# A change to a kernel

A Trainium2 kernel in raw Bass. Each change is traced through the code before it is run; then its result is given, and at the end why.

## The inputs

From the reference program:

~~~python
kernel_name = 'mk_xattn_ffn_d1_seqx_r4_d0751e'
_drawn_inputs = setup_inputs
def setup_inputs(seed: int=0):
    np.random.seed(seed)
    _w = jnp.asarray
    def _rec_inputs():
        import jax
        import jax.numpy as jnp
        _rk = jax.random.key(seed)
        x = -0.000125 + 0.9999 * jax.random.normal(jax.random.fold_in(_rk, 1), (16, 256, 256), jnp.float32)
        _lenS = 256 - jax.random.randint(jax.random.fold_in(_rk, 7), (16,), 0, max(1, 256 // 4) + 1, jnp.int32)
        _lenS2 = 256 - jax.random.randint(jax.random.fold_in(_rk, 8), (16,), 0, max(1, 256 // 4) + 1, jnp.int32)
        _ctx_1024P = jax.random.normal(jax.random.fold_in(_rk, 11), (16, 16, 256), jnp.float32)
        _ctx_1024c = jax.random.dirichlet(jax.random.fold_in(_rk, 511), 0.3 * jnp.ones((16,), jnp.float32), (16, 256))
        _ctx_1024t = jnp.einsum('bsk,bkd->bsd', _ctx_1024c, _ctx_1024P)
        _ctx_1024t = _ctx_1024t * jax.lax.rsqrt(jnp.mean(jnp.square(_ctx_1024t)) + 1e-12) * 0.953939
        ctx_1024 = -1.52775e-05 + 0.999936 * (_ctx_1024t + 0.3 * jax.random.normal(jax.random.fold_in(_rk, 611), (16, 256, 256), jnp.float32))
        return (x, ctx_1024)
    x, ctx_1024 = _rec_inputs()
    def _L0_xattn_setup():
        import jax, jax.numpy as jnp
        import numpy as np
        import math
        NHEADS = 16
        CAUSAL = True
        NEG_INF = -1e+18
        key = jax.random.key(seed)
        kq, kk, kv = jax.random.split(key, 3)
        B, S, D = (4, 2048, 256)
        q = jax.random.normal(kq, (B, S, D), dtype=jnp.float32)
        k = jax.random.normal(kk, (B, S, D), dtype=jnp.float32)
        v = jax.random.normal(kv, (B, S, D), dtype=jnp.float32)
        return {'q': q, 'k': k, 'v': v}
    _L0_xattn_all = _L0_xattn_setup()
    _L0_xattn_in = {k: v for k, v in _L0_xattn_all.items() if k in ()}
    del _L0_xattn_all
    def _L0_ffn_setup():
        import jax, jax.numpy as jnp
        import numpy as np
        B, S, D, H, E = (4, 512, 256, 1024, 8)
        key = jax.random.key(seed)
        ks = jax.random.split(key, 8)
        s_d = 1.0 / np.sqrt(D)
        s_h = 1.0 / np.sqrt(H)
        return {'x': jax.random.normal(ks[0], (B, S, D), dtype=jnp.float32), 'gate_w': jax.random.uniform(ks[1], (E, D), jnp.float32, -s_d, s_d), 'gate_b': jax.random.uniform(ks[2], (E,), jnp.float32, -s_d, s_d), 'w1': jax.random.uniform(ks[3], (E, H, D), jnp.float32, -s_d, s_d), 'b1': jax.random.uniform(ks[4], (E, H), jnp.float32, -s_d, s_d), 'w2': jax.random.uniform(ks[5], (E, D, H), jnp.float32, -s_h, s_h), 'b2': jax.random.uniform(ks[6], (E, D), jnp.float32, -s_h, s_h)}
    _L0_ffn_all = _L0_ffn_setup()
    _L0_ffn_in = {k: v for k, v in _L0_ffn_all.items() if k in ('gate_w', 'gate_b', 'w1', 'b1', 'w2', 'b2')}
    del _L0_ffn_all
    return {'x': x, 'ctx_1024': ctx_1024, 'L0_ffn_gate_w': _L0_ffn_in['gate_w'], 'L0_ffn_gate_b': _L0_ffn_in['gate_b'], 'L0_ffn_w1': _L0_ffn_in['w1'], 'L0_ffn_b1': _L0_ffn_in['b1'], 'L0_ffn_w2': _L0_ffn_in['w2'], 'L0_ffn_b2': _L0_ffn_in['b2']}
def setup_inputs(seed=0):
    import zlib
    import numpy as np
    out = dict(_drawn_inputs(seed))
    spreads = {}
    factors = {'L0_ffn_b1': 5.159, 'L0_ffn_b2': 4.053}
    for name, (base, spread) in spreads.items():
        noise = np.random.default_rng([zlib.crc32(name.encode()), seed]).standard_normal(out[name].shape)
        drawn = base * np.exp(spread * noise) if base else spread * noise
        out[name] = jnp.asarray(drawn.astype(out[name].dtype))
    for name, factor in factors.items():
        out[name] = (out[name] * factor).astype(out[name].dtype)
    return out
~~~

## The kernel

This version passes the check below.

~~~python
from contextlib import ExitStack
import numpy as np
import concourse.bass as bass
from concourse import mybir
F32 = mybir.dt.float32
F16 = mybir.dt.float16
BF16 = mybir.dt.bfloat16
I32 = mybir.dt.int32
ALU = mybir.AluOpType
ACT = mybir.ActivationFunctionType
AX_X = mybir.AxisListType.X
P = 128
HEADS = 16
EPS = 1e-5
MASKED = -4e18
W_SCALE = 64.0
G = 2
SKIPPED_ROW = 1 << 20
class Mark:
    def __init__(self, sem, value, at):
        self.sem, self.value, self.at = sem, value, at
class Queue:
    def __init__(self, sem):
        self.sem, self.steps, self.count, self.free = sem, [], 0, 0.0
    def run(self, engine):
        waited = {}
        for marks, issue, sem, inc in self.steps:
            for m in marks:
                if waited.get(m.sem, 0) < m.value:
                    engine.wait_ge(m.sem, m.value)
                    waited[m.sem] = m.value
            issue(engine).then_inc(sem, inc)
class Op:
    def __init__(self, queue, waits, issue, us, name=None, dma=None, kbytes=0):
        self.queue, self.waits, self.issue, self.us, self.name = queue, waits, issue, us, name
        self.dma, self.kbytes = dma, kbytes
class Order:
    WAKE = 0.13
    def __init__(self):
        self.marks, self.dma_free = {}, 0.0
    def start(self, op):
        at = op.queue.free
        for w in op.waits:
            if w is None:
                continue
            if not isinstance(w, Mark):
                if w[1] < 0:
                    continue
                if w not in self.marks:
                    return None
                w = self.marks[w]
            at = max(at, w.at + self.WAKE)
        return at
    def commit(self, op, at):
        marks = [w if isinstance(w, Mark) else self.marks[w] for w in op.waits
                 if w is not None and (isinstance(w, Mark) or w[1] >= 0)]
        q = op.queue
        q.free = at + op.us
        if op.dma:
            sem, value = op.dma
            q.steps.append((marks, op.issue, sem, 16))
            self.dma_free = max(self.dma_free, q.free + 0.8) + op.kbytes / 350.0
            m = Mark(sem, value, self.dma_free + 1.7)
        else:
            q.count += 1
            q.steps.append((marks, op.issue, q.sem, 1))
            m = Mark(q.sem, q.count, q.free)
        if op.name:
            self.marks[op.name] = m
        return m
    def merge(self, lanes):
        backs, lanes = zip(*lanes)
        wanted = [next(lane, None) for lane in lanes]
        while any(wanted):
            ready = [(self.start(op), n) for n, op in enumerate(wanted) if op is not None]
            ready = [(at + backs[n], n, at) for at, n in ready if at is not None]
            if not ready:
                raise RuntimeError(f"every lane waits: {[(n, o.name, o.waits) for n, o in enumerate(wanted) if o]}")
            _, n, at = min(ready)
            m = self.commit(wanted[n], at)
            try:
                wanted[n] = lanes[n].send(m)
            except StopIteration:
                wanted[n] = None
def xattn_moe_kernel(nc, x, ctx_in, gate_w, gate_b, w1, b1, w2, b2, out):
    T, D = x.shape
    E = gate_b.shape[1]
    H = w1.shape[2] * P // D
    HD = D // HEADS
    KD, KH = D // P, H // P
    NT = T // P
    NG = NT // G
    BANDS = HEADS // 2
    NTILES = NT + E - 1
    STRIDE = T + 2 * P
    ROW = D + 4
    HALF = 512
    SCALE = 1.0 / float(np.sqrt(HD))
    WC = H
    CHUNKS = 2 * E * KD * H // WC
    assert KD * H == KH * D
    dve_us = lambda n: 0.065 + n / 960
    act_us = lambda n: 0.21 + n / 1200
    pool_us = lambda n: 0.1 + n * 0.0021
    pe_us = lambda n: max(n, 64) / 2400 + 0.003
    pe32_us = lambda n: max(0.213, 4 * n / 2400)
    def band_size(b):
        return 2 * G * (2 * b + 2) * HD
    sorted_rows = nc.dram_tensor("sorted_rows", [E * STRIDE, ROW], F32).ap()
    BLOCKS = H // HALF + 1
    bias_rows = nc.dram_tensor("bias_rows", [E, BLOCKS * 3, HALF], BF16).ap()
    stack = ExitStack()
    with stack:
        def sb(name, shape, dt=F32):
            return stack.enter_context(nc.sbuf_tensor(name, shape, dt))
        def ps(name):
            return stack.enter_context(nc.psum_tensor(name, [P, HALF], F32))
        def sem(name):
            return stack.enter_context(nc.semaphore(name))
        ident = sb("ident", [P, P])
        minus_ident = sb("minus_ident", [P, P], F16)
        before = sb("before", [P, P], BF16)
        ones_bf = sb("ones_bf", [P, P], BF16)
        ones_row = sb("ones_row", [1, P])
        minus_half = sb("minus_half", [P, G])
        first_wins = sb("first_wins", [P, G, E])
        region = sb("region", [P, G, E])
        gate_sb = sb("gate_sb", [P, KD, E])
        gate_b_sb = sb("gate_b_sb", [1, E])
        w1_hi, w1_lo, w2_hi, w2_lo = [sb(n, [P, E * KD * H], F16) for n in ("w1_hi", "w1_lo", "w2_hi", "w2_lo")]
        XR = 4
        x_sb = sb("x_sb", [P, XR, G * D])
        c_sb = sb("c_sb", [P, 2, G * D])
        vt_sb = sb("vt_sb", [P, 2, G * D])
        q_sb = sb("q_sb", [P, G * D])
        a_sb = sb("a_sb", [P, 2, G * D])
        s_sb = sb("s_sb", [P, G * D])
        d_sb = sb("d_sb", [P, G * D])
        o_sb = sb("o_sb", [P, G * D])
        DVE_BANDS = tuple(reversed(range(BANDS - 2)))
        TOP = 4
        TQ = HEADS - TOP
        TC = TOP * G * HEADS
        PR = 2
        prod = sb("prod", [P, PR, band_size(DVE_BANDS[0])])
        pprod = sb("pprod", [P, 2, TC * HD])
        passed = sb("passed", [P, G, D], BF16)
        xstat = sb("xstat", [P, 2, 4, G])
        rowmax = sb("rowmax", [P, 2, HEADS * G])
        rowsum = sb("rowsum", [P, 2, HEADS * G])
        pay = sb("pay", [P, 2, G, ROW])
        stat1 = sb("stat1", [P, 2, 4, G])
        xn1 = sb("xn1", [P, G * D])
        route = sb("route", [P, 6, G * E])
        top = sb("top", [P, 2, G])
        onehot = sb("onehot", [P, NT, E], BF16)
        seen = sb("seen", [P, NT + 1, E], BF16)
        slot_f = sb("slot_f", [P, G])
        slot_i = sb("slot_i", [P, 2, G], I32)
        used = sb("used", [1, E])
        left = sb("left", [1, E])
        pick_hot = sb("pick_hot", [1, E])
        pick_v = sb("pick_v", [1, 4])
        plan = sb("plan", [1, NTILES], I32)
        count_i = sb("count_i", [1, E], I32)
        FR = 4
        rows = sb("rows", [P, FR, ROW])
        brow = sb("brow", [BLOCKS * 3, 2, HALF], BF16)
        block_sum = sb("block_sum", [BLOCKS * 3, BLOCKS, P], BF16)
        xn2 = sb("xn2", [P, D])
        xt_hi = sb("xt_hi", [P, D], F16)
        xt_lo = sb("xt_lo", [P, D], F16)
        h_parts = sb("h_parts", [P, 2 * 2 * H], F16)
        h_hi = [h_parts[:, n * 2 * H:n * 2 * H + H] for n in range(2)]
        h_lo = [h_parts[:, n * 2 * H + H:(n + 1) * 2 * H] for n in range(2)]
        w_in = [h_parts[:, n * 2 * WC:(n + 1) * 2 * WC].bitcast(F32) for n in range(2)]
        q_ps, a_ps, r_ps, m_ps, h0_ps, h1_ps, y_bank, top_ps = [ps(n) for n in
            ("q_ps", "a_ps", "r_ps", "m_ps", "h0_ps", "h1_ps", "y_ps", "top_ps")]
        h_ps = (h0_ps, h1_ps)
        xt2_ps, y_ps = m_ps[:, 0:D], y_bank[:, 0:D]
        LG = r_ps[:, 0:G * E]
        RK = r_ps[:, G * E:2 * G * E]
        CN = r_ps[:, 2 * G * E:2 * G * E + E]
        pe, act, dve, pool, sp = [Queue(sem(n)) for n in ("s_pe", "s_act", "s_dve", "s_pool", "s_sp")]
        s_x = [sem(f"s_x{n}") for n in range(XR)]
        s_c = [sem(f"s_c{n}") for n in range(2)]
        s_w = [sem(f"s_w{n}") for n in range(2)]
        s_gate, s_bias_in, s_bias_out, s_fill = [sem(n) for n in ("s_gate", "s_bias_in", "s_bias_out", "s_fill")]
        s_scatter = [sem(f"s_scatter{n}") for n in range(2)]
        s_rows = [sem(f"s_rows{n}") for n in range(FR)]
        s_brow = [sem(f"s_brow{n}") for n in range(2)]
        s_out = [sem(f"s_out{n}") for n in range(FR)]
        x_v = x.rearrange("(i p g) d -> i p (g d)", p=P, g=G)
        c_v = ctx_in.rearrange("(i p g) d -> i p (g d)", p=P, g=G)
        KB_GROUP = P * G * D * 4 / 1024
        def load_x():
            for i in range(NG):
                r = i % XR
                yield Op(sp, [("x1", i - XR)], lambda e, i=i, r=r: e.dma_start(x_sb[:, r, :], x_v[i]),
                         0.5, ("x", i), (s_x[r], 16 * (i // XR + 1)), KB_GROUP)
        def load_context():
            for i in range(NG):
                c = i % 2
                yield Op(sp, [("qk", i - 2), ("qk_pool", i - 2), ("vt", i - 2)],
                         lambda e, i=i, c=c: e.dma_start(c_sb[:, c, :], c_v[i]),
                         0.5, ("c", i), (s_c[c], 16 * (i // 2 + 1)), KB_GROUP)
        def weights():
            def load(n):
                src = (w1, w2)[n % 2].rearrange("p e w -> p (e w)")[:, n // 2 * WC:(n // 2 + 1) * WC]
                return Op(sp, [("weight_lo", n - 2, WC // HALF - 1)], lambda e: e.dma_start(w_in[n % 2], src),
                          0.5, ("weight_in", n), (s_w[n % 2], 16 * (n // 2 + 1)), P * WC * 4 / 1024)
            yield load(0)
            yield load(1)
            for n in range(CHUNKS):
                at = n // 2 * WC
                hi, lo = ((w1_hi, w1_lo), (w2_hi, w2_lo))[n % 2]
                high = yield Op(act, [("weight_in", n)], lambda e, n=n, hi=hi, at=at: e.activation(
                    hi[:, at:at + WC], w_in[n % 2], ACT.Copy, scale=W_SCALE), act_us(WC))
                if n % 2:
                    yield Op(dve, [high], lambda e, n=n, hi=hi, lo=lo, at=at: e.scalar_tensor_tensor(
                        out=lo[:, at:at + WC], in0=w_in[n % 2], scalar=W_SCALE, in1=hi[:, at:at + WC],
                        op0=ALU.mult, op1=ALU.subtract), dve_us(WC), ("weight_lo", n, WC // HALF - 1))
                    if n + 2 < CHUNKS:
                        yield load(n + 2)
                    continue
                for c in range(WC // HALF):
                    cols = slice(at + c * HALF, at + (c + 1) * HALF)
                    yield Op(pe, [("weight_in", n), ("weight_lo", n - 2, c), ("ident", 0)],
                             lambda e, n=n, c=c: e.matmul(
                                 h_ps[c][:], ident[:], w_in[n % 2][:, c * HALF:(c + 1) * HALF],
                                 start=True, stop=False), pe32_us(HALF))
                    k = yield Op(pe, [high, ("minus_ident", 0)], lambda e, c=c, hi=hi, cols=cols: e.matmul(
                        h_ps[c][:], minus_ident[:], hi[:, cols], start=False, stop=True), pe_us(HALF))
                    yield Op(act, [k], lambda e, c=c, lo=lo, cols=cols: e.activation(
                        lo[:, cols], h_ps[c][:], ACT.Copy, scale=W_SCALE),
                             act_us(HALF), ("weight_lo", n, c))
                if n + 2 < CHUNKS:
                    yield load(n + 2)
            M["weights", 0] = M["weight_lo", CHUNKS - 1, WC // HALF - 1]
            M["weights", 1] = M["weight_lo", CHUNKS - 2, WC // HALF - 1]
        def small_constants():
            k = yield Op(pool, [], lambda e: e.memset(ident[:], 1.0), 0.2)
            yield Op(pool, [k], lambda e: e.affine_select(
                out=ident[:], in_=ident[:], compare_op=ALU.is_equal, fill=0.0, base=0,
                pattern=[[-1, P]], channel_multiplier=1), 0.25, ("ident", 0))
            yield Op(pool, [("ident", 0)], lambda e: e.tensor_scalar(
                minus_ident[:], ident[:], -1.0 / W_SCALE, 0.0, ALU.mult, ALU.add), 0.25, ("minus_ident", 0))
            k = yield Op(pool, [], lambda e: e.memset(ones_bf[:], 1.0), 0.2)
            yield Op(pool, [k], lambda e: e.affine_select(
                out=before[:], in_=ones_bf[:], compare_op=ALU.is_gt, fill=0.0, base=0,
                pattern=[[1, P]], channel_multiplier=-1), 0.25, ("before", 0))
            yield Op(pool, [], lambda e: e.memset(minus_half[:], -0.5), 0.1, ("minus_half", 0))
            k = yield Op(pool, [], lambda e: e.memset(block_sum[:], 1.0), 0.3)
            k = yield Op(pool, [k], lambda e: e.affine_select(
                out=block_sum[:], in_=block_sum[:], compare_op=ALU.is_ge, fill=0.0, base=0,
                pattern=[[-3, BLOCKS], [0, P]], channel_multiplier=1), 0.5)
            yield Op(pool, [k], lambda e: e.affine_select(
                out=block_sum[:], in_=block_sum[:], compare_op=ALU.is_ge, fill=0.0, base=2,
                pattern=[[3, BLOCKS], [0, P]], channel_multiplier=-1), 0.5, ("block_sum", 0))
            yield Op(dve, [], lambda e: e.memset(s_sb[:], MASKED), 0.6, ("masked", 0))
            yield Op(dve, [], lambda e: e.memset(seen[:, 0, :], 0.0), 0.1)
            yield Op(dve, [], lambda e: e.memset(ones_row[:], 1.0), 0.1)
            for n in range(E):
                yield Op(dve, [], lambda e, n=n: e.memset(first_wins[:, :, n], float(E - n)), 0.1)
                yield Op(dve, [], lambda e, n=n: e.memset(region[:, :, n], float(n * STRIDE)), 0.1)
                yield Op(dve, [], lambda e, n=n: e.memset(used[:, n:n + 1], float(E - 1 - n) / E), 0.1,
                         ("tables", 0) if n == E - 1 else None)
        BW = BLOCKS * HALF
        setup = pprod[0:E].rearrange("p a b -> p (a b)")
        bias_wide = setup[:, 0:BW]
        bias_parts = setup[:, BW:BW + 3 * BW // 2].bitcast(BF16).rearrange("p (n w) -> p n w", n=3)
        def small_inputs():
            z = yield Op(dve, [], lambda e: e.memset(bias_wide[:, H + D:], 0.0), 0.1)
            yield Op(sp, [], lambda e: e.dma_start(bias_wide[:, 0:H], b1), 0.5, None, (s_bias_in, 32), 32)
            k = yield Op(sp, [], lambda e: e.dma_start(bias_wide[:, H:H + D], b2), 0.5, None, (s_bias_in, 32), 8)
            yield Op(sp, [], lambda e: e.dma_start(gate_sb[:], gate_w), 0.5, None, (s_gate, 32), 8)
            yield Op(sp, [], lambda e: e.dma_start(gate_b_sb[:], gate_b), 0.5, ("gate", 0), (s_gate, 32), 1)
            us = dve_us(BW)
            k = yield Op(dve, [k], lambda e: e.tensor_scalar(
                bias_wide[:, 0:H], bias_wide[:, 0:H], W_SCALE, None, ALU.mult), us)
            k = yield Op(dve, [k], lambda e: e.tensor_scalar(
                bias_wide[:, H:H + D], bias_wide[:, H:H + D], W_SCALE * W_SCALE, None, ALU.mult), us)
            for n in range(3):
                k = yield Op(dve, [k], lambda e, n=n: e.tensor_copy(bias_parts[:, n, :], bias_wide), us)
                if n < 2:
                    k = yield Op(dve, [k], lambda e, n=n: e.tensor_tensor(
                        bias_wide, bias_wide, bias_parts[:, n, :], ALU.subtract), us)
            for n in range(3):
                yield Op(sp, [k], lambda e, n=n: e.dma_start(
                    bias_rows.rearrange("e (c n) w -> e c n w", n=3)[:, :, n, :],
                    bias_parts[:, n, :].rearrange("e (c w) -> e c w", c=BLOCKS)),
                         0.5, ("bias_rows", 0), (s_bias_out, 48), 8)
        def ln_stats(src, st, passed, waits):
            for g in range(G):
                k = yield Op(act, waits, lambda e, g=g: e.activation(
                    passed(g), src(g), ACT.Identity, accum_out=st[:, 0, g:g + 1]), act_us(D) + 0.09)
            k = yield Op(pool, [k], lambda e: e.tensor_scalar(
                st[:, 0, :], st[:, 0, :], -1.0 / D, 0.0, ALU.mult, ALU.add), 0.16)
            for g in range(G):
                k2 = yield Op(act, [k], lambda e, g=g: e.activation(
                    passed(g), src(g), ACT.Square, bias=st[:, 0, g:g + 1], accum_out=st[:, 1, g:g + 1]),
                    act_us(D) + 0.09)
            k = yield Op(pool, [k2], lambda e: e.tensor_scalar(
                st[:, 1, :], st[:, 1, :], 1.0 / D, EPS, ALU.mult, ALU.add), 0.16)
            return k
        def x_stats():
            for i in range(NG):
                st = xstat[:, i % 2]
                x_g = lambda g, i=i: x_sb[:, i % XR, g * D:(g + 1) * D]
                k = yield from ln_stats(x_g, st, lambda g: passed[:, g],
                                        [("x", i), ("q_psum", i - 2), ("q", i - 2), ("q_shift", i - 1)])
                k = yield Op(pool, [k, ("minus_half", 0)], lambda e, st=st: e.tensor_tensor(
                    st[:, 2, :], st[:, 1, :], minus_half[:], ALU.pow), 0.63)
                yield Op(pool, [k], lambda e, st=st: e.tensor_tensor(
                    st[:, 3, :], st[:, 0, :], st[:, 2, :], ALU.mult), 0.15, ("q_shift", i))
        def queries(dst, name, frees):
            for i in range(NG):
                st = xstat[:, i % 2]
                for g in range(G):
                    o = dst.rearrange("p (h g d) -> p g h d", h=HEADS, g=G)[:, g]
                    s = x_sb[:, i % XR, g * D:(g + 1) * D].rearrange("p (h d) -> p h d", h=HEADS)
                    yield Op(act, [("q_shift", i)] + frees(i), lambda e, g=g, o=o, s=s, st=st: e.activation(
                        o, s, ACT.Identity, scale=st[:, 2, g:g + 1], bias=st[:, 3, g:g + 1]),
                        act_us(D) + 0.1, (name, i) if g == G - 1 else None)
        def turned_values():
            for i in range(NG):
                v = c_sb[:, i % 2, :].rearrange("p (g k d) -> p g d k", g=G, k=HEADS)
                o = vt_sb[:, i % 2, :].rearrange("p (g d k) -> p g d k", g=G, k=HEADS)
                for g in range(G):
                    yield Op(act, [("c", i), ("pv", i - 2), ("pv_pool", i - 2)],
                             lambda e, g=g, o=o, v=v: e.copy(o[:, g], v[:, g]), act_us(D),
                             ("vt", i) if g == G - 1 else None)
        def qk_operands(b, q, c):
            K = 2 * b + 2
            q_ = q[:, 2 * b * G * HD:(2 * b + 2) * G * HD].rearrange("p (qg d) -> p qg d", d=HD)
            c_ = c.rearrange("p (g k d) -> p g (k d)", g=G, k=HEADS)[:, :, 0:K * HD]
            return (q_.unsqueeze(2).to_broadcast([P, 2 * G, K, HD]),
                    c_.unsqueeze(1).to_broadcast([P, 2, G, K * HD]))
        def pv_operands(b, a, v):
            K = 2 * b + 2
            a_ = a[:, 2 * b * G * HEADS:(2 * b + 2) * G * HEADS].rearrange("p (qg k) -> p qg k", k=HEADS)[:, :, 0:K]
            v_ = v.rearrange("p (gd k) -> p gd k", k=HEADS)[:, :, 0:K]
            return (a_.unsqueeze(2).to_broadcast([P, 2 * G, HD, K]),
                    v_.unsqueeze(1).to_broadcast([P, 2, G * HD, K]))
        def product(kind, i, b, dst, waits, name):
            n, K = band_size(b), 2 * b + 2
            if kind == "qk":
                in0, in1 = qk_operands(b, q_ps[:], c_sb[:, i % 2, :])
                o = dst[:, 0:n].rearrange("p (qg k d) -> p qg k d", qg=2 * G, k=K)
            else:
                in0, in1 = pv_operands(b, a_ps[:], vt_sb[:, i % 2, :])
                o = dst[:, 0:n].rearrange("p (qg d k) -> p qg d k", qg=2 * G, k=K)
            return Op(dve, waits, lambda e: e.tensor_tensor(o, in0, in1, ALU.mult), dve_us(n), name)
        def band_sum(kind, i, b, src, waits, name):
            n, K = band_size(b), 2 * b + 2
            if kind == "qk":
                o = s_sb[:, 2 * b * G * HEADS:(2 * b + 2) * G * HEADS] \
                    .rearrange("p (qg k) -> p qg k", k=HEADS)[:, :, 0:K]
                v = src[:, 0:n].rearrange("p (qg k d) -> p qg k d", k=K, d=HD)
            else:
                o = o_sb[:, 2 * b * G * HD:(2 * b + 2) * G * HD]
                v = src[:, 0:n].rearrange("p (qgd k) -> p qgd k", k=K)
            return Op(dve, waits, lambda e: e.tensor_reduce(o, v, AX_X, ALU.add), dve_us(n), name)
        def top_products():
            def one(kind, i):
                if kind == "qk":
                    ready, dst = [("q", i), ("c", i), ("bias_rows", 0)], pprod[:, 0, :]
                    fixed = q_sb[:, TQ * G * HD:].rearrange("p (q g d) -> p q g d", q=TOP, g=G)
                    moving = c_sb[:, i % 2, :].rearrange("p (g kd) -> p g kd", g=G)
                else:
                    ready, dst = [("a", i), ("vt", i), ("bias_rows", 0)], pprod[:, 1, :]
                    fixed = a_sb[:, i % 2, TQ * G * HEADS:].rearrange("p (q g k) -> p q g k", q=TOP, g=G)
                    moving = vt_sb[:, i % 2, :].rearrange("p (g dk) -> p g dk", g=G)
                o = dst.rearrange("p (qg m n) -> p qg m n", qg=TOP * G, m=HEADS)
                fixed = fixed.rearrange("p q g n -> p (q g) n").unsqueeze(2).to_broadcast([P, TOP * G, HEADS, HD])
                moving = moving.unsqueeze(1).to_broadcast([P, TOP, G, HEADS * HD])
                return Op(pool, ready + [(kind + "_top_added", i - 1)],
                          lambda e: e.tensor_tensor(o, fixed, moving, ALU.mult), pool_us(TC * HD), (kind + "_pool", i))
            yield one("qk", 0)
            for i in range(NG):
                if i + 1 < NG:
                    yield one("qk", i + 1)
                yield one("pv", i)
        def top_sums():
            def one(kind, i, bank_read):
                src = pprod[:, ("qk", "pv").index(kind), :].rearrange("p (c n) -> p c n", n=HD)
                acc = top_ps[:, ("qk", "pv").index(kind) * TC:][:, 0:TC]
                for n in range(HD):
                    yield Op(pe, [(kind + "_pool", i), bank_read, ("ident", 0)],
                             lambda e, n=n: e.matmul(acc, ident[:], src[:, :, n], start=n == 0, stop=n == HD - 1),
                             pe32_us(TC), (kind + "_top_added", i) if n == HD - 1 else None)
                free, dst = [(("minus_max", i - 1), s_sb), (("attended", i - 1), o_sb)][kind == "pv"]
                return (yield Op(act, [(kind + "_top_added", i), free, ("masked", 0)],
                                 lambda e: e.copy(dst[:, TQ * G * HEADS:], acc), act_us(TC), (kind + "_top", i)))
            k = yield from one("qk", 0, None)
            for i in range(NG):
                if i + 1 < NG:
                    k = yield from one("qk", i + 1, k)
                k = yield from one("pv", i, k)
        prod_free = [None] * PR
        prod_next = [0]
        def vector_bands(kind, i):
            if kind == "qk":
                ready, free = [("q_psum", i), ("c", i)], [("minus_max", i - 1), ("masked", 0)]
            else:
                ready, free = [("a_psum", i), ("vt", i)], [("attended", i - 1)]
            behind = None
            for b in DVE_BANDS + (None,):
                if b is not None:
                    r = prod_next[0] % PR
                    prod_next[0] += 1
                    k = yield product(kind, i, b, prod[:, r, :], ready + [prod_free[r]],
                                      (kind, i) if b == DVE_BANDS[-1] else None)
                if behind:
                    pb, pr, pk = behind
                    prod_free[pr] = yield band_sum(kind, i, pb, prod[:, pr, :], [pk] + free, (kind + "_sum", i, pb))
                behind = (b, r, k)
        def attention():
            for i in range(NG + 1):
                if i < NG:
                    yield from vector_bands("qk", i)
                    sums = [("qk_sum", i, b) for b in DVE_BANDS] + [("qk_top", i)]
                    s = s_sb[:]
                    corner = bass.AP(tensor=s.tensor, offset=s.offset + 1, ap=[
                        list(s.ap[0]), [2 * G * HEADS + 2, BANDS], [HEADS, G]])
                    k = yield Op(dve, sums, lambda e, corner=corner: e.memset(corner, MASKED), 0.08)
                    for q in range(TQ, HEADS - 2, 2):
                        late = s[:, q * G * HEADS:(q + 2) * G * HEADS] \
                            .rearrange("p (qg k) -> p qg k", k=HEADS)[:, :, q + 2:]
                        k = yield Op(dve, [("qk_top", i)], lambda e, late=late: e.memset(late, MASKED), 0.08)
                    yield Op(dve, [k, ("minus_max", i - 2)], lambda e, i=i: e.tensor_reduce(
                        rowmax[:, i % 2, :], s_sb[:].rearrange("p (qg k) -> p qg k", k=HEADS), AX_X, ALU.max),
                        dve_us(G * D), ("max", i))
                if i > 0:
                    j = i - 1
                    yield Op(dve, [("a", j), ("attended", j - 2)], lambda e, j=j: e.tensor_reduce(
                        rowsum[:, j % 2, :], a_sb[:, j % 2, :].rearrange("p (qg k) -> p qg k", k=HEADS),
                        AX_X, ALU.add), dve_us(G * D), ("sum", j))
                    yield from vector_bands("pv", j)
                    yield Op(dve, [("sum", j)], lambda e, j=j: e.reciprocal(
                        rowsum[:, j % 2, :], rowsum[:, j % 2, :]), 0.27, ("inverse", j))
        def softmax():
            for i in range(NG):
                st = s_sb[:].rearrange("p (qg k) -> p qg k", k=HEADS)
                mx = rowmax[:, i % 2, :].unsqueeze(2).to_broadcast([P, HEADS * G, HEADS])
                dt = d_sb[:].rearrange("p (qg k) -> p qg k", k=HEADS)
                yield Op(pool, [("max", i), ("a", i - 1), ("a_psum", i - 1)],
                         lambda e, st=st, mx=mx, dt=dt: e.tensor_tensor(dt, st, mx, ALU.subtract),
                         pool_us(G * D), ("minus_max", i))
                yield Op(act, [("minus_max", i), ("pv_pool", i - 2), ("sum", i - 2)],
                         lambda e, i=i: e.activation(a_sb[:, i % 2, :], d_sb[:], ACT.Exp, scale=SCALE),
                         act_us(G * D), ("a", i))
                yield Op(act, [("minus_max", i), ("pv", i - 1)],
                         lambda e: e.activation(a_ps[:], d_sb[:], ACT.Exp, scale=SCALE),
                         act_us(G * D), ("a_psum", i))
        def residual(i):
            r = i % 2
            o = o_sb[:].rearrange("p (qg d) -> p qg d", d=HD)
            inv = rowsum[:, r, :].unsqueeze(2).to_broadcast([P, HEADS * G, HD])
            k = yield Op(pool, [("inverse", i), ("pv_top", i)] + [("pv_sum", i, b) for b in DVE_BANDS],
                         lambda e: e.tensor_tensor(o, o, inv, ALU.mult), pool_us(G * D))
            for g in range(G):
                xo = x_sb[:, i % XR, g * D:(g + 1) * D].rearrange("p (q d) -> p q d", q=HEADS)
                oo = o_sb[:].rearrange("p (q g d) -> p g q d", q=HEADS, g=G)[:, g]
                po = pay[:, r, g, 0:D].rearrange("p (q d) -> p q d", q=HEADS)
                yield Op(pool, [k, ("scatter", i - 2), ("q", i), ("q_psum", i)],
                         lambda e, xo=xo, oo=oo, po=po: e.tensor_tensor(po, xo, oo, ALU.add),
                         pool_us(D), ("x1", i) if g == G - 1 else None)
            M["attended", i] = M["x1", i]
        def row_tails(i):
            r = i % 2
            yield Op(pool, [("scatter", i - 2)], lambda e: e.iota(
                pay[:, r, :, :].bitcast(I32)[:, :, D + 2], pattern=[[1, G]], base=i * P * G, channel_multiplier=G),
                0.08, ("ids", i))
            yield Op(pool, [("scatter", i - 2)], lambda e: e.memset(pay[:, r, :, D + 3], 0.0), 0.04, ("pad", i))
        def gate(i):
            r = i % 2
            st = stat1[:, r]
            k = yield from ln_stats(lambda g: pay[:, r, g, 0:D], st, lambda g: xn1[:, g * D:(g + 1) * D],
                                    [("x1", i), ("logits", i - 1)])
            k = yield Op(pool, [k, ("minus_half", 0)], lambda e: e.tensor_tensor(
                pay[:, r, :, D + 1], st[:, 1, :], minus_half[:], ALU.pow), 0.63)
            shift = yield Op(pool, [k], lambda e: e.tensor_tensor(
                pay[:, r, :, D], st[:, 0, :], pay[:, r, :, D + 1], ALU.mult), 0.15, ("ln1_shift", i))
            for g in range(G):
                k = yield Op(act, [shift, ("logits", i - 1)], lambda e, g=g: e.activation(
                    xn1[:, g * D:(g + 1) * D], pay[:, r, g, 0:D], ACT.Identity,
                    scale=pay[:, r, g, D + 1:D + 2], bias=pay[:, r, g, D:D + 1]), act_us(D) + 0.1, ("xn1", i))
            for n in range(G * KD):
                k2 = yield Op(pe, [k, ("ident", 0), ("slots", i - 1),
                                     ("pick", picks_after(i - 1) - 1)], lambda e, n=n: e.transpose(
                    r_ps[:, n * P:(n + 1) * P], xn1[:, n * P:(n + 1) * P], ident[:]), 0.21)
            k = yield Op(act, [k2], lambda e: e.copy(xn1[:], r_ps[:]), act_us(G * D))
            for g in range(G):
                o = LG[:, g * E:(g + 1) * E]
                for k_ in range(KD):
                    n = g * KD + k_
                    yield Op(pe, [k, ("gate", 0)], lambda e, n=n, k_=k_, o=o: e.matmul(
                        o, xn1[:, n * P:(n + 1) * P], gate_sb[:, k_, :], start=(k_ == 0), stop=False), 0.43)
                yield Op(pe, [("tables", 0)], lambda e, o=o: e.matmul(
                    o, ones_row[:], gate_b_sb[:], start=False, stop=True), 0.43, ("logits", i) if g == G - 1 else None)
        def choose(i):
            v = [route[:, n, :].rearrange("p (g e) -> p g e", g=G) for n in range(6)]
            lg = LG.rearrange("p (g e) -> p g e", g=G)
            bc = lambda n: top[:, n, :].unsqueeze(2).to_broadcast([P, G, E])
            oh = onehot[:, i * G:(i + 1) * G, :]
            k = yield Op(dve, [("logits", i)], lambda e: e.tensor_reduce(top[:, 0, :], lg, AX_X, ALU.max), 0.08)
            k = yield Op(dve, [k], lambda e: e.tensor_tensor(v[0], lg, bc(0), ALU.is_ge), 0.08)
            k = yield Op(dve, [k, ("tables", 0)], lambda e: e.tensor_tensor(v[1], v[0], first_wins[:], ALU.mult), 0.08)
            k = yield Op(dve, [k], lambda e: e.tensor_reduce(top[:, 1, :], v[1], AX_X, ALU.max), 0.08)
            k = yield Op(dve, [k], lambda e: e.tensor_tensor(oh, v[1], bc(1), ALU.is_equal), 0.08, ("hot", i))
            for n in range(i * G, (i + 1) * G):
                k = yield Op(dve, [k], lambda e, n=n: e.tensor_tensor(
                    seen[:, n + 1, :], seen[:, n, :], onehot[:, n, :], ALU.add), 0.08,
                    ("seen", i) if n == (i + 1) * G - 1 else None)
        def rank(i):
            for g in range(G):
                n = i * G + g
                o = RK[:, g * E:(g + 1) * E]
                yield Op(pe, [("hot", i), ("before", 0)], lambda e, n=n, o=o: e.matmul(
                    o, before[:], onehot[:, n, :], start=True, stop=False), 0.06)
                yield Op(pe, [("seen", i)], lambda e, n=n, o=o: e.matmul(
                    o, ones_bf[:], seen[:, n, :], start=False, stop=True), 0.06)
            yield Op(pe, [], lambda e: e.matmul(CN, ones_bf[:], seen[:, (i + 1) * G, :], start=True, stop=True),
                     0.06, ("ranked", i))
        def scatter(i):
            r = i % 2
            v = [route[:, n, :].rearrange("p (g e) -> p g e", g=G) for n in range(6)]
            rk = RK.rearrange("p (g e) -> p g e", g=G)
            k = yield Op(dve, [("ranked", i)], lambda e: e.tensor_tensor(v[2], rk, region[:], ALU.add), 0.08)
            k = yield Op(dve, [k], lambda e: e.tensor_tensor(
                v[3], v[2], onehot[:, i * G:(i + 1) * G, :], ALU.mult), 0.08)
            k = yield Op(dve, [k], lambda e: e.tensor_reduce(slot_f[:], v[3], AX_X, ALU.add), 0.08)
            k = yield Op(dve, [k, ("scatter", i - 2)], lambda e: e.tensor_copy(slot_i[:, r, :], slot_f[:]),
                         0.08, ("slots", i))
            for g in range(G):
                yield Op(pool, [k, ("ids", i), ("pad", i), ("ln1_shift", i), ("x1", i)],
                         lambda e, g=g: e.indirect_dma_start(
                             out=sorted_rows, out_offset=bass.IndirectOffsetOnAxis(ap=slot_i[:, r, g:g + 1], axis=0),
                             in_=pay[:, r, g, :], in_offset=None, bounds_check=E * STRIDE - 1, oob_is_err=False),
                         1.04, ("scatter", i) if g == G - 1 else None, (s_scatter[r], 16 * G * (i // 2 + 1)), 130)
        def picks_after(i):
            n = (i + 1) * G * P - E * (P - 1)
            return NTILES if i == NG - 1 else max(0, (n - 1) // P + 1)
        group_of = {}
        for i in range(NG):
            for j in range(picks_after(i - 1), picks_after(i)):
                group_of[j] = i
        def pick(j, i):
            k = yield Op(dve, [("ranked", i), ("tables", 0), ("pick", j - 1), ("plan", j - 1)],
                         lambda e: e.tensor_tensor_reduce(
                             left[:], CN[0:1, :], used[:], 1.0, -1e9, ALU.add, ALU.max, pick_v[:, 0:1]), 0.09)
            k = yield Op(dve, [k], lambda e: e.tensor_scalar(
                pick_hot[:], left[:], pick_v[:, 0:1], None, ALU.is_equal), 0.13)
            k = yield Op(dve, [k], lambda e: e.tensor_tensor_reduce(
                left[:], pick_hot[:], used[:], 1.0, 0.0, ALU.mult, ALU.add, pick_v[:, 1:2]), 0.09)
            yield Op(dve, [k], lambda e: e.tensor_scalar(
                plan[:, j:j + 1], pick_v[:, 1:2], -float(E), float(E - 1), ALU.mult, ALU.add), 0.07, ("plan", j))
            yield Op(dve, [k], lambda e: e.scalar_tensor_tensor(
                out=used[:], in0=pick_hot[:], scalar=-float(P), in1=used[:], op0=ALU.mult, op1=ALU.add),
                0.08, ("pick", j))
        def fill():
            filler = prod[:, 0, 0:2 * ROW].rearrange("p (r c) -> p r c", r=2)
            k = yield Op(dve, [("ranked", NG - 1)], lambda e: e.tensor_copy(count_i[:], CN[0:1, :]), 0.08)
            k2 = yield Op(pool, [("pv_sum", NG - 1, b) for b in DVE_BANDS],
                          lambda e: e.memset(filler, 0.0), 0.6)
            k2 = yield Op(pool, [k2], lambda e: e.memset(filler.bitcast(I32)[:, :, D + 2], SKIPPED_ROW), 0.1)
            for n in range(E):
                def issue(eng, n=n):
                    count = eng.value_load(count_i[0:1, n:n + 1], min_val=0, max_val=T)
                    row = nc.snap(count + n * STRIDE, min_val=0, max_val=E * STRIDE - 2 * P)
                    return eng.dma_start(
                        sorted_rows[bass.ds(row, 2 * P), :].rearrange("(p r) c -> p r c", r=2), filler)
                yield Op(sp, [k, k2], issue, 0.6, ("filled", 0), (s_fill, 16 * E), 260)
        def residuals():
            for i in range(NG):
                yield from residual(i)
                yield from row_tails(i)
        def gates():
            for i in range(NG):
                yield from gate(i)
        def routing():
            for i in range(NG):
                yield from choose(i)
                yield from rank(i)
                yield from scatter(i)
        def picks():
            for i in range(NG):
                for j in range(picks_after(i - 1), picks_after(i)):
                    yield from pick(j, i)
        def fetch():
            for j in range(NTILES):
                r, i = j % FR, group_of[j]
                waits = [("plan", j), ("scatter", i), ("scatter", i - 1), ("stored", j - FR)]
                if i == NG - 1:
                    waits.append(("filled", 0))
                def issue_rows(eng, j=j, r=r):
                    u = eng.value_load(plan[0:1, j:j + 1], min_val=0, max_val=E * (T + P))
                    row = nc.snap((u & (E - 1)) * STRIDE + (u >> (E.bit_length() - 1)),
                                  min_val=0, max_val=E * STRIDE - P)
                    return eng.dma_start(rows[:, r, :], sorted_rows[bass.ds(row, P), :])
                def issue_bias(eng, j=j, r=r):
                    u = eng.value_load(plan[0:1, j:j + 1], min_val=0, max_val=E * (T + P))
                    e_ = nc.snap(u & (E - 1), min_val=0, max_val=E - 1)
                    return eng.dma_start(brow[:, j % 2, :].unsqueeze(1), bias_rows[bass.ds(e_, 1), :, :]
                                         .rearrange("e r w -> r e w"))
                yield Op(sp, waits, issue_rows, 0.7, ("rows", j), (s_rows[r], 16 * (j // FR + 1)), 130)
                yield Op(sp, [("plan", j), ("bias_rows", 0), ("down_bias", j - 2)], issue_bias, 0.6,
                         ("brow", j), (s_brow[j % 2], 16 * (j // 2 + 1)), 8)
        def expert_inputs():
            for j in range(NTILES):
                r = j % FR
                k = yield Op(act, [("rows", j), ("expert_t", j - 1)], lambda e, r=r: e.activation(
                    xn2[:], rows[:, r, 0:D], ACT.Identity, scale=rows[:, r, D + 1:D + 2], bias=rows[:, r, D:D + 1]),
                    act_us(D) + 0.1)
                for k_ in range(KD):
                    k2 = yield Op(pe, [k, ("xt_lo", j - 1), ("ident", 0)], lambda e, k_=k_: e.transpose(
                        xt2_ps[:, k_ * P:(k_ + 1) * P], xn2[:, k_ * P:(k_ + 1) * P], ident[:]),
                        0.21, ("expert_t", j) if k_ == KD - 1 else None)
                k = yield Op(act, [k2, ("up", j - 1)], lambda e: e.copy(xt_hi[:], xt2_ps), act_us(D), ("xt_hi", j))
                yield Op(dve, [k, ("up", j - 1)], lambda e: e.tensor_tensor(
                    xt_lo[:], xt2_ps, xt_hi[:], ALU.subtract), dve_us(D), ("xt_lo", j))
        weights_at = {}
        def up(j):
            def first(eng):
                u = eng.value_load(plan[0:1, j:j + 1], min_val=0, max_val=E * (T + P))
                weights_at[j] = nc.snap((u & (E - 1)) * (KD * H), min_val=0, max_val=(E - 1) * KD * H)
                return eng.matmul(h_ps[0][:, 0:P], brow[:, j % 2, 0:P], block_sum[:, 0, :], start=True, stop=False)
            for n in range(KH):
                c, at = n * P // HALF, n * P % HALF
                o = h_ps[c][:, at:at + P]
                if n == 0:
                    yield Op(pe, [("xt_lo", j), ("xt_hi", j), ("brow", j), ("weights", 0), ("weights", 1), ("plan", j), ("block_sum", 0),
                                  ("h_lo", j - 1, 0)], first, 0.3)
                else:
                    yield Op(pe, [("h_lo", j - 1, c)], lambda e, o=o, c=c, at=at: e.matmul(
                        o, brow[:, j % 2, at:at + P], block_sum[:, c, :], start=True, stop=False), pe_us(P))
                for k_ in range(KD):
                    for w, xt in ((w1_hi, xt_hi), (w1_hi, xt_lo), (w1_lo, xt_hi)):
                        last = k_ == KD - 1 and w is w1_lo
                        name = ("up_part", j, c) if last and (n + 1) * P % HALF == 0 else None
                        k = yield Op(pe, [], lambda e, o=o, n=n, k_=k_, w=w, xt=xt, last=last: e.matmul(
                            o, w[:, bass.ds(weights_at[j] + (k_ * H + n * P), P)],
                            xt[:, k_ * P:(k_ + 1) * P], start=False, stop=last), pe_us(P), name)
            M["up", j] = k
        def down(j):
            yield Op(pe, [("y", j - 1), ("h_lo", j, 0)], lambda e: e.matmul(
                y_ps, block_sum[:, BLOCKS - 1, :], brow[:, j % 2, 0:D], start=True, stop=False), pe_us(D), ("down_bias", j))
            for n in range(KH):
                for h, w in ((h_hi, w2_hi), (h_hi, w2_lo), (h_lo, w2_hi)):
                    last = n == KH - 1 and h is h_lo
                    yield Op(pe, [("h_lo", j, n * P // HALF)], lambda e, n=n, h=h, w=w, last=last: e.matmul(
                        y_ps, h[j % 2][:, n * P:(n + 1) * P], w[:, bass.ds(weights_at[j] + n * D, D)],
                        start=False, stop=last), pe_us(D), ("down", j) if last else None)
        def ups():
            for j in range(NTILES):
                yield from up(j)
        def downs():
            for j in range(NTILES):
                yield from down(j)
        def relus():
            for j in range(NTILES):
                for c in range(H // HALF):
                    cols = slice(c * HALF, (c + 1) * HALF)
                    k = yield Op(act, [("up_part", j, c), ("down", j - 2), ("weights", 0), ("weights", 1)],
                                 lambda e, j=j, c=c, cols=cols: e.activation(h_hi[j % 2][:, cols], h_ps[c][:], ACT.Relu),
                                 act_us(HALF))
                    yield Op(dve, [k, ("down", j - 2)], lambda e, j=j, c=c, cols=cols: e.scalar_tensor_tensor(
                        out=h_lo[j % 2][:, cols], in0=h_ps[c][:], scalar=0.0, in1=h_hi[j % 2][:, cols],
                        op0=ALU.max, op1=ALU.subtract), dve_us(HALF), ("h_lo", j, c))
        def results():
            for j in range(NTILES):
                r = j % FR
                k = yield Op(dve, [("down", j)], lambda e, r=r: e.scalar_tensor_tensor(
                    out=rows[:, r, 0:D], in0=y_ps, scalar=1.0 / (W_SCALE * W_SCALE), in1=rows[:, r, 0:D],
                    op0=ALU.mult, op1=ALU.add), dve_us(D), ("y", j))
                yield Op(pool, [k], lambda e, r=r: e.indirect_dma_start(
                    out=out, out_offset=bass.IndirectOffsetOnAxis(
                        ap=rows[:, r, :].bitcast(I32)[:, D + 2:D + 3], axis=0),
                    in_=rows[:, r, 0:D], in_offset=None, bounds_check=T - 1, oob_is_err=False),
                    1.04, ("stored", j), (s_out[r], 16 * (j // FR + 1)), 128)
        order = Order()
        M = order.marks
        order.merge([
            (0.0, load_x()), (0.0, load_context()), (0.0, small_constants()), (0.0, small_inputs()),
            (0.0, fill()), (0.0, residuals()), (0.0, gates()), (0.0, routing()), (0.0, picks()), (0.0, fetch()), (0.0, results()), (0.0, expert_inputs()), (0.0, relus()),
            (0.0, downs()), (0.0, ups()), (0.0, softmax()), (0.0, x_stats()),
            (0.0, queries(q_ps[:], "q_psum", lambda i: [("qk", i - 1)])),
            (0.0, queries(q_sb[:], "q", lambda i: [("qk_pool", i - 1)])),
            (0.0, turned_values()), (0.0, top_products()), (0.0, top_sums()), (0.0, attention()), (-2.0, weights()),
        ])
        block = stack.enter_context(nc.Block())
        @block.sync
        def _(eng):
            sp.run(eng)
            for r in range(FR):
                eng.wait_ge(s_out[r], 16 * ((NTILES - r + FR - 1) // FR))
        @block.scalar
        def _(eng):
            act.run(eng)
        @block.vector
        def _(eng):
            dve.run(eng)
        @block.gpsimd
        def _(eng):
            pool.run(eng)
        @block.tensor
        def _(eng):
            pe.run(eng)
def kernel(x, ctx_1024, L0_ffn_gate_w, L0_ffn_gate_b, L0_ffn_w1, L0_ffn_b1, L0_ffn_w2, L0_ffn_b2):
    import concourse.bacc as bacc
    from concourse.bass_utils import run_bass_kernel_spmd
    B, S, D = x.shape
    E, H, _ = L0_ffn_w1.shape
    lay = np.ascontiguousarray
    arrays = {
        "x": lay(x).reshape(B * S, D),
        "ctx": lay(ctx_1024).reshape(B * S, D),
        "gate_w": lay(np.transpose(np.reshape(L0_ffn_gate_w, (E, D // P, P)), (2, 1, 0))),
        "gate_b": lay(np.reshape(L0_ffn_gate_b, (1, E))),
        "w1": lay(np.transpose(np.reshape(L0_ffn_w1, (E, H, D // P, P)), (3, 0, 2, 1))).reshape(P, E, (D // P) * H),
        "b1": lay(L0_ffn_b1),
        "w2": lay(np.transpose(np.reshape(L0_ffn_w2, (E, D, H // P, P)), (3, 0, 2, 1))).reshape(P, E, (H // P) * D),
        "b2": lay(L0_ffn_b2),
    }
    nc = bacc.Bacc("TRN2", target_bir_lowering=False, num_devices=1)
    args = [nc.dram_tensor(n, a.shape, mybir.dt.from_np(a.dtype), kind="ExternalInput").ap() for n, a in arrays.items()]
    res = nc.dram_tensor("result", (B * S, D), F32, kind="ExternalOutput").ap()
    xattn_moe_kernel(nc, *args, res)
    got = run_bass_kernel_spmd(nc, [arrays], core_ids=[0])
    return got.results[0]["result"].reshape(B, S, D)
~~~

## The check

Each version is built for the chip and then run in the instruction-level simulator with its race detector on. The run must end, and the outputs must be finite and agree with the reference within bounds. A version can fail by a data race, a semaphore race, a deadlock, NaN or inf, wrong values, a read of memory that it has not written, or a refusal by the build. The simulator fills memory that was never written with NaN and refuses most reads of bytes that still belong to an earlier tile.

## Change 1, to the kernel above

~~~diff
--- before.py
+++ after.py
@@ -137,12 +137,12 @@
         s_sb = sb("s_sb", [P, G * D])
         d_sb = sb("d_sb", [P, G * D])
         o_sb = sb("o_sb", [P, G * D])
-        DVE_BANDS = tuple(reversed(range(BANDS - 2)))
+        DVE_BANDS = (5, 0, 4, 1, 3, 2)
+        PLACE = {5: (0, 3), 0: (768, 2), 4: (896, 2), 1: (0, 5), 3: (256, 5), 2: (768, 4)}
         TOP = 4
         TQ = HEADS - TOP
         TC = TOP * G * HEADS
-        PR = 2
-        prod = sb("prod", [P, PR, band_size(DVE_BANDS[0])])
+        prod = sb("prod", [P, max(at + band_size(b) for b, (at, _) in PLACE.items())])
         pprod = sb("pprod", [P, 2, TC * HD])
         passed = sb("passed", [P, G, D], BF16)
         xstat = sb("xstat", [P, 2, 4, G])
@@ -397,8 +397,7 @@
                 if i + 1 < NG:
                     k = yield from one("qk", i + 1, k)
                 k = yield from one("pv", i, k)
-        prod_free = [None] * PR
-        prod_next = [0]
+        summed = {}
         def vector_bands(kind, i):
             if kind == "qk":
                 ready, free = [("q_psum", i), ("c", i)], [("minus_max", i - 1), ("masked", 0)]
@@ -407,14 +406,13 @@
             behind = None
             for b in DVE_BANDS + (None,):
                 if b is not None:
-                    r = prod_next[0] % PR
-                    prod_next[0] += 1
-                    k = yield product(kind, i, b, prod[:, r, :], ready + [prod_free[r]],
+                    k = yield product(kind, i, b, prod[:, PLACE[b][0]:], ready + [summed.get(PLACE[b][1])],
                                       (kind, i) if b == DVE_BANDS[-1] else None)
                 if behind:
-                    pb, pr, pk = behind
-                    prod_free[pr] = yield band_sum(kind, i, pb, prod[:, pr, :], [pk] + free, (kind + "_sum", i, pb))
-                behind = (b, r, k)
+                    pb, pk = behind
+                    summed[pb] = yield band_sum(kind, i, pb, prod[:, PLACE[pb][0]:], [pk] + free,
+                                                (kind + "_sum", i, pb))
+                behind = (b, k)
         def attention():
             for i in range(NG + 1):
                 if i < NG:
@@ -560,7 +558,7 @@
                 out=used[:], in0=pick_hot[:], scalar=-float(P), in1=used[:], op0=ALU.mult, op1=ALU.add),
                 0.08, ("pick", j))
         def fill():
-            filler = prod[:, 0, 0:2 * ROW].rearrange("p (r c) -> p r c", r=2)
+            filler = prod[:, 0:2 * ROW].rearrange("p (r c) -> p r c", r=2)
             k = yield Op(dve, [("ranked", NG - 1)], lambda e: e.tensor_copy(count_i[:], CN[0:1, :]), 0.08)
             k2 = yield Op(pool, [("pv_sum", NG - 1, b) for b in DVE_BANDS],
                           lambda e: e.memset(filler, 0.0), 0.6)
@@ -605,7 +603,7 @@
                     return eng.dma_start(brow[:, j % 2, :].unsqueeze(1), bias_rows[bass.ds(e_, 1), :, :]
                                          .rearrange("e r w -> r e w"))
                 yield Op(sp, waits, issue_rows, 0.7, ("rows", j), (s_rows[r], 16 * (j // FR + 1)), 130)
-                yield Op(sp, [("plan", j), ("bias_rows", 0), ("down_bias", j - 2)], issue_bias, 0.6,
+                yield Op(sp, [("plan", j), ("bias_rows", 0), ("up", j - 2), ("down_bias", j - 2)], issue_bias, 0.6,
                          ("brow", j), (s_brow[j % 2], 16 * (j // 2 + 1)), 8)
         def expert_inputs():
             for j in range(NTILES):
~~~

### Trace

1. Hunks, in the diff's order.
- Hunk 1: `DVE_BANDS` goes from (5,4,3,2,1,0) to (5,0,4,1,3,2). A table `PLACE` maps each band to (offset, band whose sum it waits for). `PR` goes, and `prod` becomes a 2-D SBUF tensor.
- Hunk 2: `prod_free` and `prod_next` are replaced by the dict `summed`, keyed by band.
- Hunk 3: a product writes `prod[:, PLACE[b][0]:]` and waits on `summed.get(PLACE[b][1])`. A sum reads `prod[:, PLACE[pb][0]:]`. All of these wait on `s_dve`.
- Hunk 4: `filler` becomes `prod[:, 0:2 * ROW]`.
- Hunk 5: the `brow` DMA on SP also waits on `("up", j - 2)`, a mark on `s_pe`.

2. Sizes. G=2 and HD=16, so `band_size(b)` = 4·(2b+2)·16 = 128(b+1). The element ranges in `prod` are:
- b5: [0,768)
- b0: [768,896)
- b4: [896,1536)
- b1: [0,256)
- b3: [256,768)
- b2: [768,1152)

The maximum is 1536 fp32, and the old size was 2·768 = 1536, so SBUF use is unchanged. `product` and `band_sum` slice `[:, 0:n]` from the offset, and every end is at most 1536. Offsets count fp32 elements, so alignment holds. Each sum reads exactly the range its own product wrote.

3. The DVE order of one call is P5, P0, S5, P4, S0, P1, S4, P3, S1, P2, S3, S2. On the final `None` trip, `behind` = (2, k) gives S2, and `behind = (None, k)` is never used. Is any product written over a range whose sum has not yet been issued? P0 lies beside b5. P4 follows S5 and is disjoint from b0. P1 follows S5 and is disjoint from b4. P3 is disjoint from b1, and S4 precedes it. P2 overlaps b0 and b4, both summed earlier, and is disjoint from b3. The next P5 comes after S1 and S3. The next P0 and P4 come after S2. In program order no data is clobbered.

4. The semaphores behind those overwrites. `s_dve` counts up by one per DVE op through `then_inc`, and `Queue.run` emits `wait_ge` on it even for the same engine. The Trainium skill, PSUM — Partial Sum Buffer, states that the VectorE queue is strict FIFO and that an increment attached to an instruction fires on its completion. A wait for count N means N DVE instructions have completed. The same page gives the DVE queue as in order, so the wait covers the earlier sums. The old ring relied on explicit waits for write-after-read, so each new product is checked for one:
- P5 waits `summed[3]`, the previous call's S3. It overlaps the previous b1, b3 and b5. S5 and S1 precede S3, so it is covered.
- P0 waits `summed[2]`, the previous S2. It overlaps the previous b2 and b0, so it is covered.
- P4 waits the previous S2. It overlaps b2 in [896,1152) and the previous b4, whose S4 precedes S2.
- P1 waits `summed[5]`. S5 of this call was yielded on the b=0 trip, so the mark is fresh. It overlaps b5.
- P3 waits this call's S5 and overlaps b5 in [256,768). The previous S3 is older still.
- P2 waits `summed[4]`, set on the b=1 trip. It overlaps b0 and b4, and S0 precedes S4.

Each overwritten product is also complete by then, because its sum waited on `pk`.

5. First, middle and last calls. In qk(0), `summed` is empty. P5, P0 and P4 get `None`, which both `start` and `commit` skip, and nothing earlier touches `prod`. P1, P3 and P2 get real marks. The calls run qk0, qk1, pv0, qk2, pv1 and so on up to pv7 (NG = 32/2 = 16 groups, since T = 4096 and NT = 32, so the last call is pv15). All of them run in the single `attention` lane with identical ranges for both kinds, so `summed` always holds the previous call's marks. The wait list is evaluated when the `Op` is built, after the earlier yields have returned. No mark is stale.

6. The name `(kind, i)` moves from band 0 to band 2, which is still `DVE_BANDS[-1]` and the last product issued. Its users free `q_ps` (`("qk", i - 1)`), `c_sb` (`("qk", i - 2)`), `vt_sb` (`("pv", i - 2)`) and `a_ps` (`("pv", i - 1)`). Does P2's mark cover P5, P0, P4, P1 and P3? Its count is above theirs on `s_dve`. P2 also waited S4, which waited P4. P3 directly precedes S1 and P2 on the in-order queue. ScalarE therefore cannot rewrite those PSUM banks under a DVE read.

7. Outputs of the sums. The set of bands {0..5} is unchanged, and each writes its own slice of `s_sb` or `o_sb`. The `corner` memset and `residual` wait on all `_sum` names through `for b in DVE_BANDS`. The order of the bands does not change any arithmetic, because each `tensor_reduce` stands alone. The first sum, S5, still carries the `free` waits, as does every other sum.

8. `filler` covers [0,520) of `prod`, which holds b1, b3 and b5 ranges. The Pool memset waits on `("pv_sum", NG - 1, b)` for all six bands, and pv15 is the last call to touch `prod`. The rearrange to r=2 with 260 columns works on a contiguous 2-D slice at offset 0, the same bytes as before. The `bitcast(I32)` applies to the same view. The memset writes all 520 elements before the DMAs read them, through `k2`.

9. The new wait `("up", j - 2)`. For j=0 and j=1 the index is negative and the wait is skipped. `M["up", j]` is set when the generator resumes after the last up matmul is committed. `Order.start` returns `None` until then, so the fetch lane only stalls. Is there a cycle? `up(j-2)` needs `brow` j-2, `xt` j-2 (from rows j-2), `plan` j-2 and `h_lo` j-3, all issued earlier in the fetch lane or independent of it. The existing wait `("down_bias", j - 2)` needs `("h_lo", j-2, 0)`, which needs only `up_part` c=0. The new wait extends this to the c=1 bias matmuls, which read `brow[:, j % 2]`. It adds order and blocks nothing that `up(j-2)` depends on.

10. Deadlock at run time. Every op is committed only after all the marks it waits on are committed, so the queues follow one topological order. The changed timings reshuffle the interleave. Does the new schedule expose an order that held only by luck? For `brow`, the new wait makes the order explicit. In `r_ps`, the transposes wait on `("slots", i - 1)` and the last pick, whatever the schedule. `top_ps` users are chained through `bank_read`. The `up` matmuls for n=1..3 use `start=True` in a bank whose earlier groups are finished, within one lane. The DVE total work per call is the same, so the shift in the schedule is small. A full audit of every unchanged lane under the new interleave is not carried out here.

11. Weighing. No fault was found in the changed lines. The riskiest new access is P2's write to [768,1152), over both b0 and b4. It is closed by `2: (768, 4)`: S4 is issued after S0, and the wait on S4's count covers both. Next is P4 over the previous b2, closed by `4: (896, 2)`. The remaining risk is a latent race elsewhere that the new interleave uncovers. The forecast is a pass.

Verdict before the run: it passes the check (chance of passing: 85 in 100).

### Result

The version passed the check.

## Why change 1 passed

A near version failed with a data race:

~~~text
RaceCondition: Single-core race (core 0)
READ(brow) without proper synchronization with prior op WRITE(brow) that updates s_brow0 to 160, but this READ only waited on s_brow0 >= 144. The prior op is SDMA packets on HWDGE queue of SP (qSPDynamicHW) engines 0,1,2,3,4,5,6,7,8 (#108 on engine 0).
Prior Instruction I-1057 :  SP DMACopy out=[dt.bfloat16@brow_set:[[1024, 9], [1, 512]], R64[SP_bcreg0_lo:SP_bcreg0_hi]] in=[dt.bfloat16@bias_rows_set:R[SP_tmp_1055][[512, 9], [1, 512]], R64[SP_bcreg0_lo:SP_bcreg0_hi]] queue=qSPDynamicHW mode=Copy oob_is_err=True cce_op=AluOpType.bypass single_packet=False ant_dge_precooked=True  update:S[s_brow0]+=16
[cut]
~~~

From that version to this one:

~~~diff
--- before.py
+++ after.py
@@ -604,5 +604,5 @@
                                          .rearrange("e r w -> r e w"))
                 yield Op(sp, waits, issue_rows, 0.7, ("rows", j), (s_rows[r], 16 * (j // FR + 1)), 130)
-                yield Op(sp, [("plan", j), ("bias_rows", 0), ("down_bias", j - 2)], issue_bias, 0.6,
+                yield Op(sp, [("plan", j), ("bias_rows", 0), ("up", j - 2), ("down_bias", j - 2)], issue_bias, 0.6,
                          ("brow", j), (s_brow[j % 2], 16 * (j // 2 + 1)), 8)
         def expert_inputs():
~~~

The weak place is the two-slot `brow[:, j % 2, :]`, which SP refills for tile j after tile j-2 has used it. Tile j-2 reads it in `down_bias` and in the bias matmuls of `up`, n = 0..7. `down_bias` waits on `("h_lo", j, 0)`, which among the up marks needs only `up_part` c=0, after n=3. `Order.merge` can therefore queue it on PE ahead of some bias matmuls n=4..7, and then its mark does not cover them.

The near version's message fits this. `s_brow0` counts `16 * (j // 2 + 1)`, so 144 is tile 16 and 160 is tile 18. The DMA for tile 18 was unordered against a read for tile 16, likely a c=1 bias matmul; the reader's line is cut.

The rule is that the refill of a slot whose readers are all matmuls on PE, like `brow`, must be ordered behind the last of them, here by a wait on a mark at or after that reader. The code sets `M["up", j]` to the last up matmul. The Trainium skill, PSUM — Partial Sum Buffer, states that matmuls complete in program order, so `("up", j - 2)` covers all eight reads.

The original passing kernel also lacked this wait. It was likely protected only by an interleave that placed `down_bias` after those reads, which the new band order and `prod` waits shifted (not run). The `PLACE` waits each cover the last sum of the range overwritten.

On a chip. No chip run of this version is shown, and a pass in the simulator leaves that open.

The trace in hindsight. The forecast was right. Step 9 decided it: it saw that `down_bias` does not cover the c=1 reads of `brow` and that `("up", j - 2)` does. Step 11 still ranked P2's write as the riskiest access.

Step 5 says "up to pv7"; NG = 16, so the last call is pv15, as the same step then states. Step 9 says `h_lo` "needs only `up_part` c=0"; for a tile j, `("h_lo", j, 0)` also depends on `("down", j - 2)` and both `weights` marks, which changes nothing.

Step 10's "the shift in the schedule is small" was a guess; the near version raced without the wait. The pass settles the unaudited lanes for this interleave in the simulator only.

To carry over. When a change alters waits or order in a kernel whose queues are interleaved from estimated times, list every reader of each reused slot. Check that the refill waits on a mark that follows the last reader by dependency, not only in the current interleave.
